# Rescheduled start-up of the two-level Winograd gate/up phase: second instance unseeded and early, later token tiles, mask rows and block sums moved

A Trainium2 kernel in Tile, reviewed for correctness before it was run.

## The reference

~~~python
import numpy as np
import jax
import jax.numpy as jnp
def _softmax(x, axis=-1):
    return jax.nn.softmax(x, axis=axis)
def _gelu(x):
    return jax.nn.gelu(x, approximate=True)
def _silu(x):
    return jax.nn.silu(x)
def _sigmoid(x):
    return jax.nn.sigmoid(x)
def _layernorm(x, axis=-1, eps=1e-05):
    m = jnp.mean(x, axis=axis, keepdims=True)
    v = jnp.var(x, axis=axis, keepdims=True)
    return (x - m) / jnp.sqrt(v + eps)
def _scatter_add(tgt, idx, src, axis=0):
    return tgt.at[idx].add(src)
def _segment_sum(src, seg, n):
    return jax.ops.segment_sum(src, seg, n)
kernel_name = 'mk_recurrent_d1_jaxref_r8_570c44'
def setup_inputs(seed: int=0):
    np.random.seed(seed)
    _w = jnp.asarray
    def _L0_attn_setup():
        import jax, jax.numpy as jnp
        import numpy as np
        BLOCK_H = 32
        BLOCK_W = 32
        N_FEAT = 512
        K_FEAT = 512
        key = jax.random.key(seed)
        k1, k2, k3 = jax.random.split(key, 3)
        data = jax.random.normal(k1, (4, 128, K_FEAT), dtype=jnp.float32)
        weight = jax.random.normal(k2, (N_FEAT, K_FEAT), dtype=jnp.float32) * 0.02
        nb, kb = (N_FEAT // BLOCK_H, K_FEAT // BLOCK_W)
        block_pattern = jax.random.randint(k3, (nb, kb), 0, 2, dtype=jnp.int32)
        mask = jnp.repeat(jnp.repeat(block_pattern, BLOCK_H, axis=0), BLOCK_W, axis=1)
        return {'data': data, 'weight': weight, 'mask': mask}
    _L0_attn_in = _L0_attn_setup()
    def _L0_ffn_setup():
        import jax, jax.numpy as jnp
        import numpy as np
        RMS_EPS = 1e-05
        key = jax.random.key(seed)
        k1, k2, k3, k4 = jax.random.split(key, 4)
        B, S, H, I = (1, 256, 512, 1792)
        x = jax.random.normal(k1, (B, S, H), dtype=jnp.float32)
        ln_w = jnp.ones((H,), dtype=jnp.float32)
        gate_w = jax.random.normal(k2, (I, H), dtype=jnp.float32) * 0.02
        up_w = jax.random.normal(k3, (I, H), dtype=jnp.float32) * 0.02
        down_w = jax.random.normal(k4, (H, I), dtype=jnp.float32) * 0.02
        return {'x': x, 'ln_w': ln_w, 'gate_w': gate_w, 'up_w': up_w, 'down_w': down_w}
    _L0_ffn_in = _L0_ffn_setup()
    _d = {'L0_attn_data': _L0_attn_in['data'], 'L0_attn_weight': _L0_attn_in['weight'], 'L0_attn_mask': _L0_attn_in['mask'], 'L0_ffn_ln_w': _L0_ffn_in['ln_w'], 'L0_ffn_gate_w': _L0_ffn_in['gate_w'], 'L0_ffn_up_w': _L0_ffn_in['up_w'], 'L0_ffn_down_w': _L0_ffn_in['down_w']}
    _x0 = _d['L0_attn_data']
    _d['L0_attn_data'] = jax.random.normal(jax.random.fold_in(jax.random.key(seed), 1), (2, 1024, 512), dtype=_x0.dtype)
    del _x0
    return _d
def reference(L0_attn_data, L0_attn_weight, L0_attn_mask, L0_ffn_ln_w, L0_ffn_gate_w, L0_ffn_up_w, L0_ffn_down_w):
    def _L0_attn_ref(data, weight, mask):
        import jax, jax.numpy as jnp
        import numpy as np
        BLOCK_H = 32
        BLOCK_W = 32
        N_FEAT = 512
        K_FEAT = 512
        N, K = weight.shape
        nb, kb = (N // BLOCK_H, K // BLOCK_W)
        block_mask = mask.reshape(nb, BLOCK_H, kb, BLOCK_W).astype(jnp.float32).sum(axis=(1, 3)) > 0
        elem_mask = jnp.repeat(jnp.repeat(block_mask, BLOCK_H, axis=0), BLOCK_W, axis=1)
        w_masked = weight * elem_mask.astype(weight.dtype)
        out = jnp.einsum('bsk,nk->bsn', data, w_masked)
        return out
    def _L0_ffn_ref(x, ln_w, gate_w, up_w, down_w):
        import jax, jax.numpy as jnp
        import numpy as np
        RMS_EPS = 1e-05
        var = jnp.mean(jnp.square(x), axis=-1, keepdims=True)
        nx = x * jax.lax.rsqrt(var + RMS_EPS) * ln_w
        g = jnp.einsum('bsh,ih->bsi', nx, gate_w)
        u = jnp.einsum('bsh,ih->bsi', nx, up_w)
        return jnp.einsum('bsi,hi->bsh', jax.nn.silu(g) * u, down_w)
    x = L0_attn_data
    xn = _layernorm(x, axis=-1)
    s = _L0_attn_ref(xn, L0_attn_weight, L0_attn_mask)
    g = _silu(_L0_ffn_ref(xn, L0_ffn_ln_w, L0_ffn_gate_w, L0_ffn_up_w, L0_ffn_down_w))
    x = x + s * g
    return x
~~~

## The kernel before

This version passed the check below.

~~~python
from contextlib import ExitStack
import concourse.bass as bass
import concourse.tile as tile
from concourse import mybir
from concourse.masks import make_identity
from concourse._compat import with_exitstack
F32 = mybir.dt.float32
I32 = mybir.dt.int32
AF = mybir.ActivationFunctionType
ALU = mybir.AluOpType
AX = mybir.AxisListType
P = 128
W = 512
BLK = 32
EPS = 1e-5
OUTER = (1, 2, 6, 5, 7, 3, 4)
@with_exitstack
def tile_masked_linear_gated_ffn(
    ctx: ExitStack,
    tc: tile.TileContext,
    x: bass.AP,
    x_t: bass.AP,
    ln_w: bass.AP,
    gu: bass.AP,
    wm: bass.AP,
    mask: bass.AP,
    down: bass.AP,
    out_t: bass.AP,
):
    nc = tc.nc
    NT, H = x.shape
    KC = H // P
    G = gu.shape[0]
    NTT = NT // W
    TT = W // P
    assert KC == 4 and NTT == 4
    h_dram = tc.dram_tile([7, G, 2, P, W], F32, name="h_dram")
    s_dram = tc.dram_tile([KC, NTT, P, W], F32, name="s_dram")
    rms_dram = tc.dram_tile([NT], F32, name="rms_dram")
    acc_dram = tc.dram_tile([G + 1, P, 4, W], F32, name="acc_dram")
    dw_dram = tc.dram_tile([4, P, G, 256], F32, name="dw_dram")
    const = ctx.enter_context(tc.tile_pool(name="const", bufs=1))
    small = ctx.enter_context(tc.tile_pool(name="small", bufs=2))
    big = ctx.enter_context(tc.tile_pool(name="big", bufs=1))
    ps = ctx.enter_context(tc.tile_pool(name="ps", bufs=1, space=bass.MemoryType.PSUM))
    HD = {1: 0, 2: 1, 3: 2, 5: 3, 6: 4, 7: 5, 4: 6}
    events = []
    EARLY = {}
    def at(pos, fn, *args):
        events.append((pos, len(events), fn, args))
    RINGS = (("B1", 7), ("B2", 7), ("B6", 7), ("B5", 7), ("B7", 7), ("B3", 7), ("B4", 7),
             ("acc", 8), ("v5", 9), ("vc", 4), ("s5", 2), ("s2", 2),
             ("a1", 6), ("free", 3), ("q", 5), ("s", 4), ("c1", 4), ("tmp", 6))
    mem = big.tile([P, sum(n for _, n in RINGS), W], F32, tag="mem", name="mem")
    ring, first_slot = {}, {}
    for tag, n in RINGS:
        first_slot[tag] = sum(m for _, m in ring.values())
        ring[tag] = [0, n]
    F = first_slot
    def slot(tag, name=None):
        i, n = ring[tag]
        ring[tag][0] += 1
        return mem[:, first_slot[tag] + i % n, :]
    def slots(i, n):
        return mem[:, i : i + n, :]
    PSB = {"X": 3, "Y": 2, "Z": 1, "V": 2}
    def bank(tag, name):
        return ps.tile([P, W], F32, tag=tag, name=name, bufs=PSB[tag])
    def add(eng, o, a, b, op=ALU.add):
        eng.tensor_tensor(o, a, b, op)
    dve, pool, act = nc.vector, nc.gpsimd, nc.scalar
    lnw_sb = const.tile([P, KC], F32, tag="lnw", name="lnw_sb")
    ident = const.tile([P, P], F32, tag="ident", name="ident")
    blockones = const.tile([P, P], F32, tag="blockones", name="blockones")
    keep = const.tile([P, 4, 16], F32, tag="keep", name="keep")
    def constants():
        make_identity(nc, ident)
        nc.gpsimd.memset(blockones, 0.0)
        for b in range(P // BLK):
            nc.gpsimd.memset(blockones[b * BLK : (b + 1) * BLK, b * BLK : (b + 1) * BLK], 1.0)
    xt, raw, stat = {}, {}, {}
    agg = small.tile([P, NTT, TT, 2], F32, tag="agg", name="agg", bufs=1)
    rms = small.tile([P, NTT, TT], F32, tag="rms", name="rms", bufs=1)
    def load_x(t):
        for i in range(TT):
            xt[t, i] = mem[:, first_slot[("B6", "vc", "v5", "B4")[t]] + i, :]
            eng = nc.scalar if t == 0 and i >= 2 else nc.sync
            eng.dma_start(xt[t, i], x[(t * TT + i) * P : (t * TT + i + 1) * P, :])
    def stats(t, i):
        st = small.tile([P, 6], F32, tag="st", name=f"st_{t}_{i}")
        nc.vector.bn_stats(st, xt[t, i])
        nc.vector.bn_aggr(agg[:, t, i, :], st)
    def factors(t):
        scl = small.tile([P, TT], F32, tag="scl", name=f"scl_{t}")
        nb = small.tile([P, TT], F32, tag="nb", name=f"nb_{t}")
        stat[t] = (scl, nb)
        def last():
            nc.vector.reciprocal(scl, scl)
            nc.vector.scalar_tensor_tensor(nb, agg[:, t, :, 0], -1.0, scl, ALU.mult, ALU.mult)
        return [lambda: nc.vector.tensor_scalar(scl, agg[:, t, :, 1], 1.0 + EPS, EPS * EPS, ALU.mult, ALU.add),
                lambda: nc.scalar.activation(scl, scl, AF.Sqrt), last]
    def normalise(t, i, eng):
        scl, nb = stat[t]
        if eng is dve:
            nc.vector.tensor_scalar(xt[t, i], xt[t, i], scl[:, i : i + 1], nb[:, i : i + 1], ALU.mult, ALU.add)
            return
        nc.scalar.activation(xt[t, i], xt[t, i], AF.Identity, bias=nb[:, i : i + 1], scale=scl[:, i : i + 1])
    pt = {}
    def transpose(t, c, i, tag):
        if (t, c) not in pt:
            pt[t, c] = bank(tag, f"pt_{t}_{c}")
        nc.tensor.transpose(pt[t, c][:, i * P : (i + 1) * P], xt[t, i][:, c * P : (c + 1) * P], ident)
    def evacuate(t, c, eng):
        K, k, Hh, n = c // 2, c % 2, t // 2, t % 2
        tag = {(0, 0): "B1", (1, 0): "B2", (1, 1): "B3"}[K, Hh]
        r = slot("tmp" if (k, n) == (0, 1) else tag, f"raw_{c}_{t}")
        if eng is act:
            nc.scalar.copy(r, pt[t, c])
        else:
            nc.vector.tensor_copy(r, pt[t, c])
        raw[c, t] = r
    def rms_factor():
        def first():
            nc.vector.tensor_scalar_add(rms, agg[:, :, :, 1], EPS)
            nc.vector.reciprocal(rms, rms)
            nc.vector.tensor_mul(rms, agg[:, :, :, 1], rms)
            nc.vector.tensor_scalar_add(rms, rms, EPS)
        return [first, lambda: nc.scalar.activation(rms, rms, AF.Sqrt)]
    def rms_store():
        b = bank("V", "rms_rows")
        nc.tensor.transpose(b[: NTT * TT, :P], rms.rearrange("p t i -> p (t i)"), ident)
        rows = small.tile([NTT * TT, P], F32, tag="rms_rows", name="rms_rows", bufs=1)
        nc.vector.tensor_copy(rows, b[: NTT * TT, :P])
        nc.sync.dma_start(rms_dram.rearrange("(i p) -> i p", p=P), rows)
    rms_bc = {}
    def rms_rows(t):
        rms_bc[t] = mem[:, F["a1"] + t, :]
        nc.sync.dma_start(rms_bc[t], rms_dram[t * W : (t + 1) * W].unsqueeze(0).to_broadcast([P, W]))
    bblk, bop = {}, {}
    def outer_b(q, k, n, eng):
        B = lambda K, H_: pt[2 + n, k] if (K, H_) == (0, 1) else raw[2 * K + k, 2 * H_ + n]
        if q in (1, 2, 3):
            bblk[q, k, n] = B(*{1: (0, 0), 2: (1, 0), 3: (1, 1)}[q])
            return
        o = mem[:, F["free"], :] if (q, k, n) == (4, 0, 1) else slot("tmp" if (k, n) == (0, 1) else f"B{q}")
        a, b = {
            5: lambda: (B(0, 1), B(0, 0)),
            6: lambda: (B(1, 1), bblk[5, k, n]),
            7: lambda: (B(1, 1), B(0, 1)),
            4: lambda: (B(1, 0), bblk[6, k, n]),
        }[q]()
        add(eng, o, a, b, ALU.subtract)
        bblk[q, k, n] = o
    def inner_b(q, m, eng):
        b11, b12, b21, b22 = (bblk.get((q, k, n)) for k in (0, 1) for n in (0, 1))
        if q in (1, 2):
            b11, b21, b22 = (raw.get((2 * (q - 1) + k, n)) for k, n in ((0, 0), (1, 0), (1, 1)))
        o = slot(f"B{q}", f"t{q}_{m}")
        if q in (1, 2):
            b12 = pt[1, 2 * (q - 1)]
            if m == 6:
                b22 = pt[1, 2 * (q - 1) + 1]
        a, b = {
            5: lambda: (b12, b11),
            6: lambda: (b22, bop[q, 5]),
            7: lambda: (b22, b12),
            4: lambda: (b21, bop[q, 6]),
        }[m]()
        add(eng, o, a, b, ALU.subtract)
        bop[q, m] = o
    def operand(q, m):
        if m in (1, 2, 3):
            k, n = {1: (0, 0), 2: (1, 0), 3: (1, 1)}[m]
            if q in (1, 2, 3):
                K, Hh = {1: (0, 0), 2: (1, 0), 3: (1, 1)}[q]
                return raw[2 * K + k, 2 * Hh + n]
            return bblk[q, k, n]
        return bop[q, m]
    BLOCKS = (6, 5, 7, 3, 4)
    aq, aop, wblk = {}, {}, {}
    def w_slots(g):
        return (F["s"], F["s"] + 5) if g % 2 else (F["q"], F["a1"] + 4)
    def load_a(g, K):
        aq[g, 0, K] = mem[:, F["a1"] + 2 * (g % 3) + K, :]
        nc.sync.dma_start(aq[g, 0, K], gu[g, 0, K] if g < G else wm[0, K])
    def scaled(o, a, g, K, eng=act):
        if g == G:
            if o is not a:
                nc.scalar.copy(o, a)
            return
        for c in range(2):
            cols, w = slice(c * 256, (c + 1) * 256), lnw_sb[:, 2 * K + c : 2 * K + c + 1]
            if eng is pool:
                nc.gpsimd.tensor_scalar(o[:, cols], a[:, cols], w, None, ALU.mult)
            else:
                nc.scalar.mul(o[:, cols], a[:, cols], w)
    def scale_a(g, K, eng=act):
        scaled(aq[g, 0, K], aq[g, 0, K], g, K, eng)
    def load_block(g):
        i, _ = w_slots(g)
        wblk[g] = [mem[:, i + k, :] for k in range(5)]
        for k, (R, K) in ((1, (1, 0)), (4, (1, 1)), (0, (0, 0)), (3, (0, 1))):
            nc.sync.dma_start(wblk[g][k], gu[g, R, K] if g < G else wm[R, K])
    def outer_a(g):
        b = wblk[g]
        v = {}
        def in_bank(k, K):
            v[k] = bank("V", f"a{k}_{g}")
            scaled(v[k], b[k], g, K)
        return [lambda: scaled(b[2], b[1], g, 0), lambda: scaled(b[4], b[4], g, 1), lambda: in_bank(1, 0),
                lambda: in_bank(0, 0), lambda: add(dve, b[1], v[1], b[4]),
                lambda: add(dve, b[2], v[0], b[2], ALU.subtract), lambda: add(dve, b[0], b[1], v[0], ALU.subtract),
                lambda: in_bank(3, 1), lambda: add(dve, b[3], v[3], b[0], ALU.subtract)]
    mrows = {}
    def load_mask(R, K):
        mrows[R, K] = mem[:, F["v5"] + 2 * R + K, :].bitcast(I32)
        nc.sync.dma_start(mrows[R, K], mask[R, K])
    mask_sums = small.tile([P, 4, 16], F32, tag="mask_sums", name="mask_sums", bufs=1)
    def mask_rows(R, K):
        nc.vector.tensor_reduce(mask_sums[:, 2 * R + K, :], mrows[R, K].rearrange("p (b j) -> p b j", j=BLK), AX.X, ALU.add)
    def mask_blocks():
        pm = bank("V", "pm")
        nc.tensor.matmul(pm[:, :64], blockones, mask_sums.rearrange("p a b -> p (a b)"), start=True, stop=True)
        nc.vector.tensor_scalar(keep.rearrange("p a b -> p (a b)"), pm[:, :64], 0.0, None, ALU.is_gt)
    def mask_a(v, R, K):
        v = v.rearrange("p (b j) -> p b j", j=BLK)
        k = keep[:, 2 * R + K, :].unsqueeze(2).to_broadcast([P, 16, BLK])
        nc.gpsimd.tensor_tensor(v, v, k, ALU.mult)
    def inner_a(g, part, k0=0, n=2):
        if part == 1:
            i, si, qs = F["a1"] + 2 * (g % 3), F["s"] + 2 * (g % 2), (1, 2)
        else:
            i, si, qs = *w_slots(g), BLOCKS
        a, s = slots(i + k0, n), slots(si + k0, n)
        a11, a21, a12, a22 = (a[:, :, k * P : (k + 1) * P] for k in range(4))
        s1, s2, s3, s4 = (s[:, :, k * P : (k + 1) * P] for k in range(4))
        for k in range(n):
            aop[g, qs[k0 + k]] = {1: a11[:, k], 2: a12[:, k], 3: s4[:, k], 4: a22[:, k],
                                  5: s1[:, k], 6: s2[:, k], 7: s3[:, k]}
        return [lambda: add(pool, s1, a21, a22), lambda: add(pool, s2, s1, a11, ALU.subtract),
                lambda: add(pool, s4, a12, s2, ALU.subtract), lambda: add(pool, s3, a11, a21, ALU.subtract)]
    def weights(g, q, m):
        if q < 3 and m in (1, 2, 4):
            return aq[g, 0, q - 1][:, {1: 0, 2: 2, 4: 3}[m] * P :][:, :P]
        return aop[g, q][m]
    def instance(j, g, q, prior, dest, after):
        st = {}
        seeded = j > 0
        def mm(m, tag, key, first):
            if first and key not in st:
                st[key] = bank(tag, f"{key}_{j}")
            nc.tensor.matmul(st[key], weights(g, q, m), operand(q, m), start=first and not (key == "z" and seeded),
                             stop=True, skip_group_check=True)
        def seed():
            if seeded:
                st["z"] = bank("Z", f"z_{j}")
                nc.scalar.copy(st["z"], st["x"])
            else:
                st["s1"] = slot("s2", f"s1_{j}")
                nc.scalar.copy(st["s1"], st["x"])
        def snap(key, name, i):
            s = st[name] = slot(name, f"{name}_{j}")
            if prior is None:
                nc.scalar.copy(s, st[key])
            else:
                add(dve, s, st[key], prior(i))
        def total(key, name, i):
            if key == "z" and not seeded:
                name = "s1"
            if name:
                add(dve, dest(i), st[key], st[name])
            elif prior is None:
                nc.scalar.copy(dest(i), st[key])
            else:
                add(dve, dest(i), st[key], prior(i))
        at(EARLY.get((j, 0), 7 * j + 1), seed)
        for off, m, tag, first, snapshot, out in (
            (0, 1, "X", True, None, None),
            (2, 5, "Y", True, ("s5", 3), None),
            (3, 2, "Z", True, None, (None, 0)),
            (4, 6, "X", False, ("s2", 1), None),
            (6, 3, "Y", False, None, ("s2", 1)),
            (8, 7, "X", False, None, ("s5", 3)),
            (12, 4, "X", False, None, (None, 2)),
        ):
            key, pos = tag.lower(), 7 * j + off
            at(EARLY.get((j, m), pos), mm, m, tag, key, first)
            if snapshot:
                at(pos + 1, snap, key, *snapshot)
            elif out:
                pos += 2.3 if prior is None and m == 2 and seeded else 1
                at(pos, total, key, *out)
                after(out[1], pos)
    def group(g, where):
        def tiles(i):
            return lambda k: mem[:, i + k, :]
        acc, v5, c1 = tiles(F["acc"] + 4 * (g % 2)), tiles(F["v5"] + 4 * (g % 2)), tiles(F["c1"] if g % 2 else F["vc"])
        vc = tiles(F["tmp"] + 2 if g % 2 else F["vc"])
        h11 = tiles(F["a1"])
        gate = {}
        def silu(key, t):
            gate[key] = bank("V", f"gate_{g}_{key[2]}")
            nc.scalar.activation(gate[key], t(), AF.Silu)
        hs, hpos = {}, {}
        def h_out(key, a, b, n):
            nc.vector.tensor_mul(a(), gate[key], b())
            hs[key] = a()
            q = {(0, 0): 1, (1, 0): 2, (1, 1): 3}.get(key[:2])
            if q:
                nc.sync.dma_start(h_dram[HD[q], g, n], a())
        def done(R, Hh, tiles):
            ready = {}
            def after(i, pos):
                r, n = divmod(i, 2)
                if g == G:
                    at(pos + 1, lambda: nc.sync.dma_start(s_dram[2 * R + r, 2 * Hh + n], tiles(i)))
                    return
                ready[i] = pos
                if n in ready and n + 2 in ready:
                    key = (R, Hh, n)
                    p = max(ready[n] + 1.2, ready[n + 2] - 0.5, SILU)
                    at(p, silu, key, lambda: tiles(n))
                    hpos[key] = max(p, ready[n + 2]) + 1.3
                    at(hpos[key], h_out, key, lambda: tiles(n), lambda: tiles(n + 2), n)
            return after
        def summed(dst, src, into, then=None, engines=(pool,) * 4):
            def after(i, pos):
                at(pos + 1.2, lambda: add(engines[i], into(i), dst(i), src(i)))
                if then:
                    then(i, pos + 3.2)
            return after
        nothing = lambda i, pos: None
        setup = {
            1: (None, acc, nothing),
            2: (acc, c1, done(0, 0, c1)),
            6: (acc, acc, nothing),
            5: (None, v5, summed(v5, acc, vc)),
            7: (acc, acc, summed(v5, acc, v5, done(1, 1, v5), (dve, dve, pool, pool) if g < G else (pool,) * 4)),
            3: (vc, vc, done(0, 1, vc)),
            4: (acc, acc, done(1, 0, acc)),
        }
        for q in setup:
            instance(where[g, q], g, q, *setup[q])
        def h_sum(q, n, tile_of, a, b):
            o = hs[q, n] = tile_of()
            add(pool, o, hs[a + (n,)], hs[b + (n,)], ALU.subtract)
            nc.sync.dma_start(h_dram[HD[q], g, n], o)
        sums, rest = slots(F["acc"] + 4 * (g % 2), 4), 7 * where[g, BLOCKS[0]]
        at(7 * where[g, 1] + 15, lambda: nc.sync.dma_start(acc_dram[g], sums))
        at(rest - (14 if g else 6), lambda: nc.sync.dma_start(sums, acc_dram[g]))
        if g < G:
            def again():
                nc.sync.dma_start(slots(F["a1"], 2), h_dram[HD[1], g].rearrange("n p w -> p n w"))
                hs.update({(0, 0, n): h11(n) for n in range(2)})
            at(rest + 24, again)
            pos = 0
            for n in (1, 0):
                for q, t, i, a, b in ((5, vc, n + 2, (0, 1), (0, 0)), (7, v5, n + 2, (1, 1), (0, 1)),
                                      (6, vc, n, (1, 1), (5,))):
                    pos = max(pos, hpos[0, 1, n], hpos[1, 1, n]) + 1.45
                    at(pos, h_sum, q, n, lambda t=t, i=i: t(i), a, b)
            for n in (1, 0):
                pos = max(pos, hpos[1, 0, n]) + 1.45
                at(pos, h_sum, 4, n, lambda n=n: acc(n + 2), (1, 0), (6,))
    K3 = G // 2
    assert G == 2 * K3 + 1
    dq, ds, dh, dt = {}, {}, {}, {}
    def quad_d(i):
        return slots(i, 4).rearrange("p s w -> p (s w)")[:, : G * 256].rearrange("p (f w) -> p f w", w=256)
    def load_d(q, i):
        dq[q] = quad_d(i)
        src = {1: (0, 0), 2: (0, 1), 4: (1, 1)}.get(q)
        nc.sync.dma_start(dq[q], down[src] if src else dw_dram[(6, 3, 7, 5).index(q)])
    def outer_d(f):
        a = slots(F["a1"] + 2, 2).rearrange("p s w -> p (s w)").rearrange("p (b w) -> p b w", w=256)
        o = mem[:, F["v5"] + 8, :].rearrange("p (b w) -> p b w", w=256)
        (a11, a12, a21, a22), (s3, s1) = (a[:, b] for b in range(4)), (o[:, b] for b in range(2))
        def load():
            for b in range(4):
                nc.sync.dma_start(a[:, b], down[b // 2, b % 2, :, f])
        def store():
            nc.sync.dma_start(dw_dram[0:2, :, f].rearrange("b p w -> p b w"), a[:, 0:2])
            nc.sync.dma_start(dw_dram[2:4, :, f].rearrange("b p w -> p b w"), o)
        v = {}
        def in_bank():
            v[0] = bank("V", f"down_{f}").rearrange("p (b w) -> p b w", w=256)
            nc.scalar.copy(v[0], a[:, 0::2])
        return [load, in_bank, lambda: add(dve, s3, v[0][:, 0], a21, ALU.subtract), lambda: add(dve, s1, v[0][:, 1], a22),
                lambda: add(dve, a11, s1, v[0][:, 0], ALU.subtract), lambda: add(pool, a12, a12, a11, ALU.subtract), store]
    def inner_d(q, i):
        s = slots(i, 3).rearrange("p s w -> p (s w)").rearrange("p (m k w) -> p m k w", m=4, k=K3)
        a11, a21, a12, a22 = (dq[q][:, k : k + K3, r : r + P] for k in (0, K3) for r in (0, P))
        ds[q] = {5: s[:, 0], 6: s[:, 1], 3: s[:, 2], 7: s[:, 3], 1: a11, 2: a12, 4: a22}
        return [lambda: add(pool, s[:, 0], a21, a22), lambda: add(pool, s[:, 1], s[:, 0], a11, ALU.subtract),
                lambda: add(pool, s[:, 2], a12, s[:, 1], ALU.subtract), lambda: add(pool, s[:, 3], a11, a21, ALU.subtract)]
    def load_h(q, i, part):
        n, f0, f1 = part
        if n == 0 and f0 == 0:
            dh[q] = slots(i, 2 * G).rearrange("p (n f) w -> p n f w", n=2)
        nc.sync.dma_start(dh[q][:, n, f0:f1, :], h_dram[HD[q], f0:f1, n].rearrange("f p w -> p f w"))
    def inner_h(q, m, i):
        b11, b12, b21, b22 = (dh[q][:, n, k : k + K3, :] for k in (0, K3) for n in (0, 1))
        t = dt[q, m] = slots(i, K3)
        a, b = {5: lambda: (b12, b11), 6: lambda: (b22, dt[q, 5]),
                7: lambda: (b22, b12), 4: lambda: (b21, dt[q, 6])}[m]()
        add(dve, t, a, b, ALU.subtract)
    def first_h(q, k, i5, i7):
        st = {}
        def in_bank():
            st[0] = bank("V", f"h_{k}")
            nc.scalar.copy(st[0], dh[q][:, 1, k, :])
        def sums():
            for m, i in ((5, i5), (7, i7)):
                dt.setdefault((q, m), slots(i, K3))
            add(dve, dt[q, 5][:, k, :], st[0], dh[q][:, 0, k, :], ALU.subtract)
            add(dve, dt[q, 7][:, k, :], dh[q][:, 1, K3 + k, :], st[0], ALU.subtract)
        return in_bank, sums
    fin, at_later = {}, []
    def load_final(R, Hh, i, slot_s, slot_x):
        r, n = divmod(i, 2)
        t, m = 2 * Hh + n, 2 * R + r
        fin[m, t] = mem[:, slot_s, :], mem[:, slot_x, :]
        nc.sync.dma_start(fin[m, t][0], s_dram[m, t])
        s_tile = fin[m, t][0]
        at_later.append(lambda: nc.gpsimd.tensor_tensor(s_tile, s_tile, rms_bc[t], ALU.mult))
        nc.sync.dma_start(fin[m, t][1], x_t[m * P : (m + 1) * P, t * W : (t + 1) * W])
    def finish(R, Hh, i, y, pos, eng, part=slice(0, W), source=None):
        r, n = divmod(i, 2)
        t, m = 2 * Hh + n, 2 * R + r
        b = {}
        def silu():
            b[0] = bank("V", f"silu_{m}_{t}")
            nc.scalar.activation(b[0][:, part], y[:, part] if source is None else source(), AF.Silu)
        def last():
            add(eng, y[:, part], y[:, part], fin[m, t][1][:, part])
            nc.sync.dma_start(out_t[m * P : (m + 1) * P, t * W : (t + 1) * W][:, part], y[:, part])
        at(pos, silu)
        at(pos + 1.2, lambda: nc.vector.tensor_mul(y[:, part], b[0][:, part], fin[m, t][0][:, part]))
        at(pos + 2.2, last)
    def down_instance(o, q, where_, prior, dest, after):
        st = {}
        def mm(k, key, w, b, first):
            if first and key not in st:
                st[key] = bank(key[0].upper(), f"d{key}_{q}")
            nc.tensor.matmul(st[key], w(), b(), start=first and key != "z", stop=True, skip_group_check=True)
        last_set, parts = q == DOWN[-1], (slice(0, W // 2), slice(W // 2, 3 * W // 4), slice(3 * W // 4, W))
        def last_four(products):
            four = [(lambda k=k: ds[q][4][:, k, :], lambda k=k: dt[q, 4][:, k, :]) for k in range(K3)]
            four.append((lambda: dq[q][:, G - 1, P :], lambda: dh[q][:, 0, G - 1, :]))
            for part in parts:
                for w, b in four:
                    def one(w=w, b=b, part=part):
                        nc.tensor.matmul(st[part.start][:, part], w(), b()[:, part], start=False, stop=True,
                                         skip_group_check=True)
                    products.append((one, (part.stop - part.start) / W))
        def base_of_last():
            for part, tag in zip(parts, "XXY"):
                st[part.start] = bank(tag, f"part_{part.start}")
                add(dve, st[part.start][:, part], st["x"][:, part], prior(2)[:, part])
        products = []
        for m, key in ((1, "x"), (5, "y"), (6, "x"), (2, "z"), (None, "z"), (None, "v"), (7, "x"), (3, "y"), (None, "y"),
                       (4, "x"), (None, "x")):
            if m is None:
                r, n = {"z": (0, 0), "v": (1, 1), "y": (0, 1), "x": (1, 0)}[key]
                products.append((key, lambda r=r: dq[q][:, G - 1, r * P : (r + 1) * P],
                                 lambda n=n: dh[q][:, n, G - 1, :], key == "v"))
                continue
            if last_set and m == 4:
                last_four(products)
                break
            for k in range(K3):
                b = {1: lambda k=k: dh[q][:, 0, k, :], 2: lambda k=k: dh[q][:, 0, K3 + k, :],
                     3: lambda k=k: dh[q][:, 1, K3 + k, :]}.get(m, lambda k=k, m=m: dt[q, m][:, k, :])
                products.append((key, lambda k=k, m=m: ds[q][m][:, k, :], b, k == 0 and m in (1, 5)))
        assert len(products) == (33 if last_set else 25)
        pos = where_(21)
        for k, p in enumerate(products):
            if callable(p[0]):
                at(pos, p[0])
                pos += p[1]
            else:
                at(where_(k), mm, k, *p)
        def seed():
            st["z"] = bank("Z", f"dz_{q}")
            nc.scalar.copy(st["z"], st["x"])
        def snap(key, name, i):
            s = st[name] = slot(name)
            if prior is None:
                nc.scalar.copy(s, st[key])
            else:
                add(dve, s, st[key], prior(i))
        def total(key, i, name):
            if name:
                add(dve, dest(i), st[key], st[name])
            elif prior is None:
                nc.scalar.copy(dest(i), st[key])
            else:
                add(dve, dest(i), st[key], prior(i))
        at(where_(3), seed)
        at(where_(6), snap, "y", "s5", 3)
        at(where_(9), snap, "x", "s2", 1)
        at(where_(14), lambda: add(dve, st["s5"], st["v"], st["s5"]))
        for k, key, i, name in ((13, "z", 0, None), (17, "x", 3, "s5"), (21, "y", 1, "s2"), (25, "x", 2, None)):
            if last_set and k == 25:
                break
            at(where_(k), total, key, i, name)
            after(i, where_(k))
        if last_set:
            at(where_(17) + 0.1, base_of_last)
            for part, pos in zip(parts, (where_(23), where_(24), where_(25))):
                finish(1, 0, 2, yacc(2), pos, dve, part, lambda part=part: st[part.start][:, part])
    QUADS = ((0, 0), (1, 0), (0, 1), (1, 1))
    order = [(g, q) for g in range(G + 1) for q in (1, 2)]
    order += [(g, q) for g in range(G + 1) for q in BLOCKS]
    where = {gq: j for j, gq in enumerate(order)}
    N = len(order)
    END = 7 * N
    T = lambda us: (us - 14.9) / 0.86
    EARLY.update({(0, 1): T(11.5), (0, 0): T(12.6), (1, 1): T(12.7), (0, 2): T(12.8)})
    SILU = 26.2
    at(T(-10), load_x, 0)
    at(T(-10), lambda: nc.sync.dma_start(lnw_sb, ln_w))
    for K in range(2):
        at(T(-10), load_a, 0, K)
    at(T(-10), load_x, 1)
    for K in range(2):
        at(T(-10), load_a, 1, K)
    at(T(-10), load_x, 2)
    for K in range(2):
        at(T(-10), load_a, 2, K)
    at(T(-10), load_x, 3)
    at(T(-10), constants)
    def plan(pos, step, todo):
        for i, fn in enumerate(todo):
            at(pos + step * i, fn)
    def warm(n, b):
        for _ in range(n):
            nc.tensor.matmul(b[:, :P], ident, ident, start=True, stop=True, skip_group_check=True)
    at(T(1.4), lambda: warm(30, bank("V", "idle")))
    for t, p, step in ((0, T(8.2), 0), (1, T(13.4), 0), (2, 14.5, 1.3), (3, 22.0, 1.3)):
        plan(p, step, factors(t))
    for i in range(TT):
        half = act if i < 2 else dve
        at(T(4.5 + 0.85 * i), stats, 0, i)
        at(T(9.0 + 0.7 * (i % 2)), normalise, 0, i, half)
        at(T(10.1 + 0.8 * i), stats, 1, i)
        at(T(14.2 + 0.7 * (i % 2)), normalise, 1, i, half)
        for c in range(KC):
            at(T((10.2, 10.6, 11.0, 11.8)[c] + 0.1 * i), transpose, 0, c, (2, 3, 0, 1)[i], "XYYX"[c])
            at(T(15.3 + 0.4 * c + 0.1 * i), transpose, 1, c, (2, 3, 0, 1)[i], "XVVY"[c])
    at(T(6.0), scale_a, 0, 0, pool)
    at(T(8.2), scale_a, 0, 1, pool)
    for c in range(KC):
        at(T((10.7, 11.3, 11.9, 14.0)[c]), evacuate, 0, c, act)
        at((5.6, T(16.0), 6.0, 3.14)[c], evacuate, 1, c, act)
    for us, q, m in ((15.9, 1, 5), (16.6, 1, 6), (17.2, 1, 7), (17.8, 2, 5), (18.4, 1, 4), (19.0, 2, 6),
                     (19.6, 2, 7), (20.3, 2, 4)):
        at(T(us), inner_b, q, m, dve)
    for q in (1, 2):
        for k in (0, 1):
            for n in (0, 1):
                at(8, outer_b, q, k, n, None)
    at(T(16.4), scale_a, 1, 0)
    at(5.2, scale_a, 1, 1)
    for i in range(TT):
        at(9.6 + 1.2 * i, stats, 2, i)
        at(17.2 + 1.3 * i, stats, 3, i)
        at((30.2, 37.0, 40.9, 44.0)[i], normalise, 2, i, act)
        at(26.5 + 2.4 * i, normalise, 3, i, dve)
    plan(22.2, 1.3, rms_factor())
    for t, p0 in ((3, 37.5), (2, 51.5)):
        n = t % 2
        for k, c in enumerate((2, 3, 0, 1)):
            for i in range(TT):
                at(p0 + 2 * k + 0.01 * i, transpose, t, c, i, "V")
            if c >= 2:
                at(p0 + 2 * k + 1.2, evacuate, t, c, act)
            else:
                at(p0 + 2 * k + 1.2, outer_b, 5, c, n, dve)
                at(p0 + 2 * k + 1.21, outer_b, 7, c, n, dve)
    for k in (0, 1):
        for n in (0, 1):
            at(58, outer_b, 3, k, n, None)
    for n, p0 in ((1, 46), (0, 60)):
        for k in (0, 1):
            at(p0 + 1.5 * k, outer_b, 6, k, n, dve)
            at(p0 + 2.2 + 1.7 * k + (16 if n == 1 else 4), outer_b, 4, k, n, pool)
    for q, p in ((6, 63), (5, 70), (7, 78), (4, 90), (3, 113)):
        for off, m, eng in ((0, 5, dve), (3, 6, dve), (5.5, 7, pool), (7.5, 4, pool)):
            at(p + off, inner_b, q, m, eng)
    todo = {}
    for g in range(G + 1):
        p, rest = 7 * where[g, 1], 7 * where[g, BLOCKS[0]]
        for K in range(2):
            if g > 2:
                at(p - 22, load_a, g, K)
            if g == G:
                at(p - (10.4, 7.3)[K], lambda K=K: mask_a(aq[G, 0, K], 0, K))
            elif g > 1:
                at(p - (10.4, 7.3)[K], scale_a, g, K)
        if g:
            plan(p - 7, 1, inner_a(g, 1))
        else:
            plan(T(7.4), 0, inner_a(0, 1, 0, 1))
            plan(T(10.0), 0, inner_a(0, 1, 1, 1))
        at(rest - 29, load_block, g)
        def block_sums(g=g):
            for k, fn in enumerate(outer_a(g)):
                todo[g, k] = fn
        at(rest - 20, block_sums)
        if g == G:
            for k, (R, K) in ((1, (1, 0)), (4, (1, 1)), (0, (0, 0)), (3, (0, 1))):
                at(rest - 20.5, lambda k=k, R=R, K=K: mask_a(wblk[G][k], R, K))
        for k, off in enumerate((-19.9, -19.3, -18.1, -17, -15.95, -15.94, -15.93, -15.3, -13.95)):
            at(rest + off, lambda g=g, k=k: todo[g, k]())
        plan(rest - 13, 2.5, inner_a(g, 2, 0, 5))
    for f in range(G):
        for off, fn in zip((8, 24.6, 26.05, 26.06, 26.07, 27.5, 30), outer_d(f)):
            at(7 * where[f, BLOCKS[0]] + off, fn)
    for i, (R, K) in enumerate(QUADS):
        at(62, load_mask, R, K)
        at(68 + 1.5 * i, mask_rows, R, K)
    at(79.5, mask_blocks)
    at(120, rms_store)
    for t in range(NTT):
        at(END + 13, rms_rows, t)
    for g in range(G + 1):
        group(g, where)
    taken = {p for p, _, fn, _ in events if fn.__name__ == "mm"}
    free = [p for p in range(END, END + 25 * 7 + 20) if p not in taken]
    DOWN = (1, 2, 6, 5, 7, 3, 4)
    def D(o):
        return lambda k: free[25 * o + k] if 25 * o + k < 25 * len(DOWN) else free[25 * o + k - 1] + 1
    H0, H1 = F["B1"], F["B6"]
    TS = [F["B7"] + K3 * k for k in range(5)]
    first_t = {5: F["q"] - 1, 7: F["vc"], 6: F["a1"], 4: TS[1]}
    b11, b12, b21, b22, e0, e1 = (0, 0, K3), (1, 0, K3), (0, K3, 2 * K3), (1, K3, 2 * K3), (0, G - 1, G), (1, G - 1, G)
    QD, later = (F["a1"] + 4, F["acc"], F["s"] + 5), {}
    for o, q in enumerate(DOWN):
        if o == 0:
            parts = [(p, 7 * where[4, 6] + 4 * k) for k, p in enumerate((b11, b12, b22, b21, e0, e1))]
        elif o == 1:
            parts = [(p, END - 22 + 7 * p[0]) for p in (b11, b21, e0, b12, b22, e1)]
        else:
            d = D(o - 2)
            parts = [(b11, d(4)), (b12, d(4) + 0.1), (b21, d(14)), (b22, d(21)), (e0, d(25) + 1), (e1, d(25) + 1.1)]
        for part, pos in parts:
            at(pos, load_h, q, (H0, H1)[o % 2], part)
        for k, m in enumerate((5, 6, 7, 4)):
            if o:
                at(D(o - 1)((3, 8, 12, 18)[k]) + 0.3, inner_h, q, m, TS[(4 * o + k + 3) % 5])
            elif m in (6, 4):
                at(END + {6: -1.95, 4: 7.5}[m], inner_h, q, m, first_t[m])
        if o == 0:
            for k in range(K3):
                in_bank, sums = first_h(q, k, first_t[5], first_t[7])
                at(END - 24.4 + 7 * k, in_bank)
                at(END - 22.95 + 7 * k, sums)
        at((END - 29.8, END - 14, END + 7)[o] if o < 3 else D(o - 2)(4), load_d, q, QD[o % 3])
        def weight_sums(q=q, i=F["q"] + 2 - 3 * (o % 2), o=o):
            for k, fn in enumerate(inner_d(q, i)):
                later[o, k] = fn
        for k in range(4):
            pos = END + (-6, -4.8, 2, 4)[k] if o == 0 else D(o - 1)(10) + 2.5 * k
            if k == 0:
                at(pos, weight_sums)
            at(pos, lambda o=o, k=k: later[o, k]())
    YACC, YV5, YC = F["v5"], F["v5"] + 4, F["vc"]
    yacc, yv5, yc = (lambda i, f=f: mem[:, f + i, :] for f in (YACC, YV5, YC))
    fin_slots = tuple(range(F["acc"] + 4, F["acc"] + 8)), tuple(range(F["tmp"] + 2, F["tmp"] + 6))
    for (R, Hh), pos in (((0, 0), [D(0)(16)] * 4), ((1, 1), [D(2)(8)] * 4),
                         ((0, 1), [D(4)(20), D(4)(24), D(5)(3), D(5)(7)]),
                         ((1, 0), [D(5)(18), D(5)(22), D(6)(1), D(6)(5)])):
        for i, p in zip((0, 3, 1, 2), pos):
            at(p, load_final, R, Hh, i, fin_slots[0][i], fin_slots[1][i])
            at(p + 9, lambda: at_later.pop(0)())
    def finishing(R, Hh, y, lag, eng):
        return lambda i, pos: finish(R, Hh, i, y(i), pos + lag, eng)
    def y_sum(into, lag, then=None):
        def after(i, pos):
            at(pos + 1.2, lambda: add(pool, into(i), yv5(i), yacc(i)))
            if then:
                then(i, pos + lag)
        return after
    setup = {
        1: (None, yacc, lambda i, pos: None),
        2: (yacc, yc, finishing(0, 0, yc, 1.2, pool)),
        6: (yacc, yacc, lambda i, pos: None),
        5: (None, yv5, y_sum(yc, 0)),
        7: (yacc, yacc, y_sum(yv5, 3.2, finishing(1, 1, yv5, 0, pool))),
        3: (yc, yc, finishing(0, 1, yc, 1.2, pool)),
        4: (yacc, yacc, finishing(1, 0, yacc, 1.2, dve)),
    }
    for o, q in enumerate(DOWN):
        down_instance(o, q, D(o), *setup[q])
    with tc.manual_schedule():
        for _, _, fn, args in sorted(events, key=lambda e: e[:2]):
            fn(*args)
def kernel(**inputs):
    import numpy as np
    import concourse.bacc as bacc
    from concourse.bass_utils import run_bass_kernel_spmd
    def a(name):
        return np.asarray(inputs[name])
    x = a("L0_attn_data")
    B, S, H = x.shape
    KC = H // P
    G = a("L0_ffn_gate_w").shape[0] // P // 2
    def quads(m):
        return m.reshape(2, 2, P, 2, 2, P).transpose(0, 3, 5, 4, 1, 2).reshape(2, 2, P, 4 * P)
    def gate_up(m):
        return m.reshape(2, G, P, 2, 2, P).transpose(1, 0, 3, 5, 4, 2)[:, :, :, :, :, None, :]
    gu = np.concatenate([gate_up(a("L0_ffn_gate_w")), gate_up(a("L0_ffn_up_w"))], axis=5)
    down = a("L0_ffn_down_w").reshape(2, 2, P, 2, G, P)
    laid = {
        "x": x.reshape(B * S, H),
        "x_t": x.reshape(B * S, H).T,
        "ln_w": a("L0_ffn_ln_w").reshape(KC, P).T,
        "gu": gu.reshape(G, 2, 2, P, 4 * P),
        "wm": quads(a("L0_attn_weight")),
        "mask": quads(a("L0_attn_mask")),
        "down": down.transpose(0, 3, 5, 4, 1, 2).reshape(2, 2, P, G, 2 * P),
    }
    nc = bacc.Bacc("TRN2", target_bir_lowering=False, num_devices=1)
    arrays, args = {}, []
    for name, m in laid.items():
        m = np.ascontiguousarray(m)
        arrays[f"in_{name}"] = m
        args.append(
            nc.dram_tensor(f"in_{name}", m.shape, mybir.dt.from_np(m.dtype), kind="ExternalInput").ap()
        )
    args.append(nc.dram_tensor("out_0", (H, B * S), F32, kind="ExternalOutput").ap())
    with tile.TileContext(nc) as tc:
        tile_masked_linear_gated_ffn(tc, *args)
    r = run_bass_kernel_spmd(nc, [arrays], core_ids=[0])
    return r.results[0]["out_0"].T.reshape(B, S, H)
~~~

## The change

The change fills the tensor engine's idle time at start-up by issuing instance 1's second product right after the first tile's transposes, in a Y bank of its own. Instance 1 is therefore no longer seeded in PSUM: its first product plus the prior total is saved to SBUF and added when the z product is evacuated. Statistics, normalisation and transposes for token tiles 2 and 3, and the block differences that follow from them, move later (normalisation, transposes and most of the block differences by about 14 positions) to unload the vector and scalar engines. The mask rows move to the idle `q` slots because tile 2 now stays in `v5` longer, and two inner differences go to GpSimd.

~~~diff
--- before.py
+++ after.py
@@ -212,9 +212,9 @@
                 lambda: add(dve, b[2], v[0], b[2], ALU.subtract), lambda: add(dve, b[0], b[1], v[0], ALU.subtract),
                 lambda: in_bank(3, 1), lambda: add(dve, b[3], v[3], b[0], ALU.subtract)]
     mrows = {}
     def load_mask(R, K):
-        mrows[R, K] = mem[:, F["v5"] + 2 * R + K, :].bitcast(I32)
+        mrows[R, K] = mem[:, F["q"] + 2 * R + K, :].bitcast(I32)
         nc.sync.dma_start(mrows[R, K], mask[R, K])
     mask_sums = small.tile([P, 4, 16], F32, tag="mask_sums", name="mask_sums", bufs=1)
     def mask_rows(R, K):
         nc.vector.tensor_reduce(mask_sums[:, 2 * R + K, :], mrows[R, K].rearrange("p (b j) -> p b j", j=BLK), AX.X, ALU.add)
@@ -244,21 +244,24 @@
             return aq[g, 0, q - 1][:, {1: 0, 2: 2, 4: 3}[m] * P :][:, :P]
         return aop[g, q][m]
     def instance(j, g, q, prior, dest, after):
         st = {}
-        seeded = j > 0
+        seeded = j > 1
         def mm(m, tag, key, first):
             if first and key not in st:
-                st[key] = bank(tag, f"{key}_{j}")
+                st[key] = bank("Y" if key == "z" and j == 1 else tag, f"{key}_{j}")
             nc.tensor.matmul(st[key], weights(g, q, m), operand(q, m), start=first and not (key == "z" and seeded),
                              stop=True, skip_group_check=True)
         def seed():
             if seeded:
                 st["z"] = bank("Z", f"z_{j}")
                 nc.scalar.copy(st["z"], st["x"])
             else:
                 st["s1"] = slot("s2", f"s1_{j}")
-                nc.scalar.copy(st["s1"], st["x"])
+                if prior is None:
+                    nc.scalar.copy(st["s1"], st["x"])
+                else:
+                    add(dve, st["s1"], st["x"], prior(0))
         def snap(key, name, i):
             s = st[name] = slot(name, f"{name}_{j}")
             if prior is None:
                 nc.scalar.copy(s, st[key])
@@ -288,8 +291,10 @@
             if snapshot:
                 at(pos + 1, snap, key, *snapshot)
             elif out:
                 pos += 2.3 if prior is None and m == 2 and seeded else 1
+                if m == 2:
+                    pos = EARLY.get((j, "z"), pos)
                 at(pos, total, key, *out)
                 after(out[1], pos)
     def group(g, where):
         def tiles(i):
@@ -515,9 +520,10 @@
     where = {gq: j for j, gq in enumerate(order)}
     N = len(order)
     END = 7 * N
     T = lambda us: (us - 14.9) / 0.86
-    EARLY.update({(0, 1): T(11.5), (0, 0): T(12.6), (1, 1): T(12.7), (0, 2): T(12.8)})
+    EARLY.update({(0, 1): T(11.5), (0, 0): T(12.6), (1, 1): T(12.7), (0, 2): T(12.8), (1, 2): T(12.9),
+                  (1, 0): 4.5, (1, "z"): 7.0})
     SILU = 26.2
     at(T(-10), load_x, 0)
     at(T(-10), lambda: nc.sync.dma_start(lnw_sb, ln_w))
     for K in range(2):
@@ -536,9 +542,9 @@
     def warm(n, b):
         for _ in range(n):
             nc.tensor.matmul(b[:, :P], ident, ident, start=True, stop=True, skip_group_check=True)
     at(T(1.4), lambda: warm(30, bank("V", "idle")))
-    for t, p, step in ((0, T(8.2), 0), (1, T(13.4), 0), (2, 14.5, 1.3), (3, 22.0, 1.3)):
+    for t, p, step in ((0, T(8.2), 0), (1, T(13.4), 0), (2, 36.0, 1.2), (3, 36.1, 1.2)):
         plan(p, step, factors(t))
     for i in range(TT):
         half = act if i < 2 else dve
         at(T(4.5 + 0.85 * i), stats, 0, i)
@@ -550,26 +556,26 @@
             at(T(15.3 + 0.4 * c + 0.1 * i), transpose, 1, c, (2, 3, 0, 1)[i], "XVVY"[c])
     at(T(6.0), scale_a, 0, 0, pool)
     at(T(8.2), scale_a, 0, 1, pool)
     for c in range(KC):
-        at(T((10.7, 11.3, 11.9, 14.0)[c]), evacuate, 0, c, act)
+        at(T((10.7, 11.3, 11.9, 12.85)[c]), evacuate, 0, c, act)
         at((5.6, T(16.0), 6.0, 3.14)[c], evacuate, 1, c, act)
-    for us, q, m in ((15.9, 1, 5), (16.6, 1, 6), (17.2, 1, 7), (17.8, 2, 5), (18.4, 1, 4), (19.0, 2, 6),
-                     (19.6, 2, 7), (20.3, 2, 4)):
-        at(T(us), inner_b, q, m, dve)
+    for us, q, m, eng in ((15.9, 1, 5, dve), (16.6, 1, 6, dve), (17.2, 1, 7, dve), (17.8, 2, 5, dve), (18.4, 1, 4, pool),
+                          (18.5, 2, 6, dve), (19.6, 2, 7, dve), (19.8, 2, 4, pool)):
+        at(T(us), inner_b, q, m, eng)
     for q in (1, 2):
         for k in (0, 1):
             for n in (0, 1):
                 at(8, outer_b, q, k, n, None)
     at(T(16.4), scale_a, 1, 0)
     at(5.2, scale_a, 1, 1)
     for i in range(TT):
-        at(9.6 + 1.2 * i, stats, 2, i)
-        at(17.2 + 1.3 * i, stats, 3, i)
-        at((30.2, 37.0, 40.9, 44.0)[i], normalise, 2, i, act)
-        at(26.5 + 2.4 * i, normalise, 3, i, dve)
-    plan(22.2, 1.3, rms_factor())
-    for t, p0 in ((3, 37.5), (2, 51.5)):
+        at(14.0 + 2.5 * i, stats, 2, i)
+        at(25.0 + 3 * i, stats, 3, i)
+        at((44.0, 51.0, 55.2, 58.2)[i], normalise, 2, i, act)
+        at(40.5 + 2.4 * i, normalise, 3, i, dve)
+    plan(36.2, 1.2, rms_factor())
+    for t, p0 in ((3, 51.5), (2, 65.5)):
         n = t % 2
         for k, c in enumerate((2, 3, 0, 1)):
             for i in range(TT):
                 at(p0 + 2 * k + 0.01 * i, transpose, t, c, i, "V")
@@ -579,14 +585,14 @@
                 at(p0 + 2 * k + 1.2, outer_b, 5, c, n, dve)
                 at(p0 + 2 * k + 1.21, outer_b, 7, c, n, dve)
     for k in (0, 1):
         for n in (0, 1):
-            at(58, outer_b, 3, k, n, None)
-    for n, p0 in ((1, 46), (0, 60)):
+            at(72, outer_b, 3, k, n, None)
+    for n, p0 in ((1, 60), (0, 74)):
         for k in (0, 1):
             at(p0 + 1.5 * k, outer_b, 6, k, n, dve)
             at(p0 + 2.2 + 1.7 * k + (16 if n == 1 else 4), outer_b, 4, k, n, pool)
-    for q, p in ((6, 63), (5, 70), (7, 78), (4, 90), (3, 113)):
+    for q, p in ((6, 77), (5, 84), (7, 92), (4, 104), (3, 118)):
         for off, m, eng in ((0, 5, dve), (3, 6, dve), (5.5, 7, pool), (7.5, 4, pool)):
             at(p + off, inner_b, q, m, eng)
     todo = {}
     for g in range(G + 1):
@@ -617,10 +623,10 @@
     for f in range(G):
         for off, fn in zip((8, 24.6, 26.05, 26.06, 26.07, 27.5, 30), outer_d(f)):
             at(7 * where[f, BLOCKS[0]] + off, fn)
     for i, (R, K) in enumerate(QUADS):
-        at(62, load_mask, R, K)
-        at(68 + 1.5 * i, mask_rows, R, K)
+        at(50, load_mask, R, K)
+        at(62 + 3.5 * i, mask_rows, R, K)
     at(79.5, mask_blocks)
     at(120, rms_store)
     for t in range(NTT):
         at(END + 13, rms_rows, t)
~~~

## The check

The check is the build for the chip, then a run in the instruction-level simulator with its race detector on. The run must end, and the outputs must be finite and agree with the reference within bounds. The ways it can end:

A. it passes
B. a data race: two accesses to the same memory (SBUF, PSUM or DRAM) that nothing orders, a PSUM bank conflict among them
C. a semaphore race: a wait that different increments can meet, or an increment or clear that is not ordered with a wait and can change what the wait sees
D. deadlock or hang: instructions wait on each other for ever, whether the build finds the cycle, the simulator stops, or the run times out
E. NaN or inf turns up in an output or on the way
F. wrong values: finite, but they differ from the reference by more than the check allows
G. a read of memory that was never written or still holds another tile's data, or an access out of bounds
H. the build refuses the kernel: no space, an operand or instruction that the hardware rules do not allow, or a check of the builder such as low-precision accumulation
I. the chip stops the program with an error

## The review, before the run

G is 7, so the first phase is instances 0 to 15 and block phase 0 starts at 7·16 = 112. `T(us) = (us - 14.9) / 0.86`. Everything is emitted in position order under `tc.manual_schedule()`. Tile orders accesses to `mem`, so the risks are bank lifetimes and slots overwritten before their last read.

**PSUM Y, the place of least trust.** `PSB` gives X 3, Y 2, Z 1, V 2. Each tile is 2 KiB per partition, so all eight banks the Trainium skill's "PSUM — Partial Sum Buffer" page lists are allotted. New Y lifetimes:
- `pt_0_1` and `pt_0_2` are evacuated at T(11.3) and T(11.9), so both banks are then free.
- `z_1` is first written at T(12.9) = -2.33 through `bank("Y" if key == "z" and j == 1 else tag, ...)`. It is last read by `total` at 7.0.
- `pt_1_3` (the Y in `"XVVY"[c]`) is written by transposes at 1.86, 1.98, 2.09 and 2.21. `evacuate` reads it at 3.14, and `inner_b(2, 6)` reads it at T(18.5) = 4.19.
- `y_0` (instance 0, m = 5, no EARLY entry) is first written at position 2.

At position 2 both Y banks are held, by `z_1` and `pt_1_3`. The PE stream reaches the `y_0` matmul before the third and fourth transposes into `pt_1_3`, so that bank cannot be released ahead of `y_0`.

Waiting for `z_1` does not help. DVE reaches `inner_b(2, 6)` at 4.19, which needs the missing transposes, before `seed` at 4.5 and the z total at 7.0. ACT is also stuck: `snap` of `y_0` at 3 precedes `evacuate(1, 3)` at 3.14. With program order kept on each engine, this is a closed cycle that slot allocation meets at build. Before the change Y held only `pt_1_3` and `y_0` here, which fit.

**`free` slot, a second fault.** `bblk[4, 0, 1]` lives in `F["free"]`, which is `F["a1"] + 6`. `w_slots(0)` puts block sums at `F["a1"] + 4` to `+ 8`, which covers it. `inner_a(0, 2, 0, 5)` runs at 112 - 13 = 99, 101.5, 104 and 106.5.

`inner_b(4, 5)` and `inner_b(4, 7)` read that block at 104 and 109.5, against 90 and 95.5 before. They would read weight sums. The values would be finite but wrong, if the build got that far.

**Closed suspicions.**
- Instance 1 arithmetic: s1 = x + prior(0), then z + s1, equals the old seeded sum. `acc(0)` is written at 4, before 4.5. x is read before m = 6 accumulates at 11.
- Ring `s2`: slots run 0 (-2.67), 1 (4.5), 0 (5), 1 (12). Reads at 4, 7.0 and 7 precede each reuse.
- `raw[3, 0]` is evacuated at T(12.85), before the matmul at T(12.9).
- X: `pt_0_0` and `pt_0_3` are released before `x_1` and `pt_1_0` need banks.
- V: transposes and gates both keep their phase in the 14-position period after the +14 shift, so at most two are live.
- Pool work: m = 4 reads only `raw` and `bop`, both in SBUF. The skill's "GPSIMD Engine Reference" forbids PSUM there, and none is touched.
- Mask rows: loaded at 50, reduced at 62 to 72.5. `load_block(0)` reuses `q` at 83.
- Tile 2 leaves `v5` by about 71.5. Tile 3 leaves `B4` by about 57.6, before the first `B4` write near 79.9.
- `scl` and `nb`: two buffers, with tiles 2 and 3 live together and tiles 0 and 1 finished.
- `rms_factor` at 36.2 follows the last stats at 34.
- Other block sums: q = 6, 5, 7 and 3 are ready before their instances.

The remaining doubt is whether the builder may move the two transposes ahead of the blocked matmul. The schedule elsewhere fits bank counts exactly in program order, which suggests it does not. If it did, the `free` overwrite would give wrong values.

A 3%, B 1%, C 1%, D 73%, E 1%, F 17%, G 2%, H 2%, I 0%.

Forecast: D.

## The result

The version deadlocked.

~~~text
DeadlockException: Deadlock detected!
Tile y_0_263 (needed by I-264, InstMatmult from kernel.py::252) is waiting for a slot of tag 'Y' of pool 'ps' (bufs=2); all of that tag's slots are held by pt_1_3_259, z_1_230.
If the tiles on a line above must be live at the same time, raise bufs= for their tag or give some of them another tag.
  line 739, in kernel: with tile.TileContext(nc) as tc:
~~~

## The repair

A later version passed the same check. Against the failing version:

~~~diff
--- before.py
+++ after.py
@@ -553,7 +553,7 @@
         at(T(14.2 + 0.7 * (i % 2)), normalise, 1, i, half)
         for c in range(KC):
             at(T((10.2, 10.6, 11.0, 11.8)[c] + 0.1 * i), transpose, 0, c, (2, 3, 0, 1)[i], "XYYX"[c])
-            at(T(15.3 + 0.4 * c + 0.1 * i), transpose, 1, c, (2, 3, 0, 1)[i], "XVVY"[c])
+            at(T((15.3, 15.7, 16.1, 16.9)[c] + 0.1 * i), transpose, 1, c, (2, 3, 0, 1)[i], "XVVV"[c])
     at(T(6.0), scale_a, 0, 0, pool)
     at(T(8.2), scale_a, 0, 1, pool)
     for c in range(KC):
@@ -591,7 +591,7 @@
         for k in (0, 1):
             at(p0 + 1.5 * k, outer_b, 6, k, n, dve)
             at(p0 + 2.2 + 1.7 * k + (16 if n == 1 else 4), outer_b, 4, k, n, pool)
-    for q, p in ((6, 77), (5, 84), (7, 92), (4, 104), (3, 118)):
+    for q, p in ((6, 77), (5, 83), (4, 89), (7, 100), (3, 118)):
         for off, m, eng in ((0, 5, dve), (3, 6, dve), (5.5, 7, pool), (7.5, 4, pool)):
             at(p + off, inner_b, q, m, eng)
     todo = {}
@@ -644,7 +644,7 @@
     QD, later = (F["a1"] + 4, F["acc"], F["s"] + 5), {}
     for o, q in enumerate(DOWN):
         if o == 0:
-            parts = [(p, 7 * where[4, 6] + 4 * k) for k, p in enumerate((b11, b12, b22, b21, e0, e1))]
+            parts = [(p, 7 * where[min(k, 4) + 1, 6] + 11) for k, p in enumerate((b11, b12, b22, b21, e0, e1))]
         elif o == 1:
             parts = [(p, END - 22 + 7 * p[0]) for p in (b11, b21, e0, b12, b22, e1)]
         else:
~~~

## Which parts matter

Each of these was run through the same check:

- only the part of the repair at lines 556 to 556 (from `at(T(15.3 + 0.4 * c + 0.1 * i), transpose, 1, c, (2, 3, 0, 1)[i], "XVV`) of the failing version: gave wrong values ("output 0 (2, 1024, 512): relative error 3.124e-02 (under 2e-2 is asked for); farthest at (0, 947, 495): -1.5475255250930786 for 0.9846994876861572")
- only the part of the repair at lines 594 to 594 (from `for q, p in ((6, 77), (5, 84), (7, 92), (4, 104), (3, 118)):`) of the failing version: deadlocked, as before
- only the part of the repair at lines 647 to 647 (from `parts = [(p, 7 * where[4, 6] + 4 * k) for k, p in enumerate((b11, b12,`) of the failing version: deadlocked, as before
- the repair without its part at lines 556 to 556 (from `at(T(15.3 + 0.4 * c + 0.1 * i), transpose, 1, c, (2, 3, 0, 1)[i], "XVV`) of the failing version: deadlocked, as before
- the repair without its part at lines 594 to 594 (from `for q, p in ((6, 77), (5, 84), (7, 92), (4, 104), (3, 118)):`) of the failing version: gave wrong values ("output 0 (2, 1024, 512): relative error 3.124e-02 (under 2e-2 is asked for); farthest at (0, 947, 495): -1.5475255250930786 for 0.9846994876861572")
- the repair without its part at lines 647 to 647 (from `parts = [(p, 7 * where[4, 6] + 4 * k) for k, p in enumerate((b11, b12,`) of the failing version: passed the check

## Why

**The fault.** Three tiles need PSUM tag Y at the same moment, and `PSB` gives Y two banks. The lines responsible are these:
- `st[key] = bank("Y" if key == "z" and j == 1 else tag, f"{key}_{j}")` together with `(1, 2): T(12.9)`, both new;
- the unchanged transpose line, whose `"XVVY"[c]` puts `pt_1_3` in Y.

With `T(us) = (us - 14.9) / 0.86`, the code order is:
- `z_1` is first written by instance 1's m = 2 product at T(12.9) = -2.33. It takes one Y bank.
- `pt_1_3` is first written at T(16.5) = 1.86. Its second transpose is at 1.98. It takes the other Y bank.
- `y_0`, instance 0's m = 5 product, is at 7·0 + 2 = 2. It needs a Y bank.
- The third and fourth transposes into `pt_1_3` are at 2.09 and 2.21.

So both holders stand before the waiter, but everything that would release them stands behind it.

`pt_1_3` is read by `evacuate` at 3.14 and by `inner_b(2, 6)` at T(18.5) = 4.19. Both need all four transposes, and two of those follow the stuck matmul on the tensor engine.

`z_1` is last read by `total` at 7.0 on the vector engine. That engine reaches `inner_b(2, 6)` at 4.19 first, which waits for the same two transposes.

The tool names exactly this: `y_0_263` waits while `pt_1_3_259` and `z_1_230` hold the tag. Before the change `z_1` was in Z, and at this point Y held only `pt_1_3` and `y_0`.

The message suggests a larger `bufs=`. `PSB` already adds up to 3 + 2 + 1 + 2 = 8, and the Trainium skill's "PSUM — Partial Sum Buffer" gives eight banks per partition, so a larger Y would fit only if another tag gave up a bank. The repair changes a tag instead.

**The repair.** Line 556 gives `pt_1_3` tag V and moves its transposes to T(16.9) to T(17.2), that is 2.33 to 2.67, behind `y_0`.
- Y then holds `z_1` and `y_0`, both last read at 7, before `y_1` at 9.
- V holds `pt_1_2` and `pt_1_3`, since `pt_1_1` is last read by `inner_b(1, 6)` at 1.98.

This cures the deadlock. Every run without line 556 deadlocked, and the run with it alone built and ran to a comparison.

Moving the transposes without the tag would by count still deadlock, because `pt_1_3` would then wait on `z_1` and `y_0` (not run). Whether the new tag would do without the later position is also not run.

**A second fault lay behind it.** Line 556 alone gave wrong values, relative error 3.124e-02. So did the repair without line 594, so line 594 is needed too.

`bblk[4, 0, 1]` lies in `F["free"]`, which is `F["a1"] + 6`. `w_slots(0)` puts group 0's sums at `F["a1"] + 4` to `+ 8`, and `inner_a` writes there from 99.

The failing version places its reads of that block at 104 (m = 5) and 109.5 (m = 7). The repair reads it at 89 and 94.5. The reads had been moved behind the overwrite, so correctly ordered accesses fetched weight sums.

Line 594 also moves q = 5 and q = 7. No run separates those from q = 4, and no run names the overwritten slot; that part rests on the arithmetic.

**No part in it.** Line 647 has nothing to do with either fault: the repair without it passed, and alone it still deadlocked.

## On a chip

The deadlock is found while the kernel is built, as the tool message shows, so no program reaches a chip. The `free` overwrite behind it would, by the code, give wrong values on a chip as well, because the read is simply placed after the overwrite; no chip run is shown.

## The review in hindsight

The review was right. The deciding step was to list the lifetimes of tag Y alone, in positions, and not to stop at the eight banks being allotted: "At position 2 both Y banks are held, by `z_1` and `pt_1_3`." It then checked that neither holder could leave first. It followed the tensor engine to the third and fourth transposes, and the vector engine to `inner_b(2, 6)` at 4.19 ahead of the z total at 7.0. The tool names the same waiter and the same two holders.

It also found the second fault, the `F["free"]` block read at 104 and 109.5 after `inner_a` writes from 99. The run of line 556 alone then gave wrong values. The review placed this correctly as the fault that would show only if the build succeeded. The runs show no real flaw in it.

## What to carry to other kernels

When a product is issued earlier or moved to another PSUM tag, list every tile of the tag it uses by first write and last read, and count the tiles live at each first write. If the count exceeds `bufs`, check for each holder whether its last read needs work issued behind the waiter on the waiter's engine, or stands on its own engine behind something that does. When a block of reads is shifted later by hand, check each slot it reads for the next writer at a fixed position: dependency tracking keeps the written order, even when that order is wrong. A build that stops on one fault can hide another, so finish the trace after finding the first.
